# A change to a kernel

A Trainium2 kernel in raw Bass. Each change is traced through the code before it is run; then its result is given, and at the end why.

## The inputs

From the reference program:

~~~python
kernel_name = 'mk_hybrid_d1_jaxref_r4_32e7fc'
~~~

The reference program's inputs, by name, type and shape:

~~~text
L0_attn_a_x: float32 [4, 512, 512]
L0_attn_a_w_in: float32 [6144, 512]
L0_attn_a_w_out: float32 [512, 2048]
L0_attn_b_Wqa: float32 [512, 384]
L0_attn_b_Wqb: float32 [384, 2048]
L0_attn_b_Wkva: float32 [512, 192]
L0_attn_b_Wkvb: float32 [128, 3072]
L0_attn_b_Wo: float32 [2048, 512]
L0_ffn_gate_w: float32 [512, 8]
L0_ffn_w1: float32 [8, 512, 256]
L0_ffn_b1: float32 [8, 256]
L0_ffn_w2: float32 [8, 256, 512]
L0_ffn_b2: float32 [8, 512]
L0_ffn_shared_w1: float32 [512, 512]
L0_ffn_shared_b1: float32 [512]
L0_ffn_shared_w2: float32 [512, 512]
L0_ffn_shared_b2: float32 [512]
~~~

## The kernel

This version passes the check below. Parts that the changes do not touch are left out, as marked.

~~~python
from contextlib import ExitStack
import numpy as np
import concourse.bass as bass
from concourse import mybir
F32 = mybir.dt.float32
F32R = mybir.dt.float32r
BF16 = mybir.dt.bfloat16
I32 = mybir.dt.int32
U32 = mybir.dt.uint32
ALU = mybir.AluOpType
ACT = mybir.ActivationFunctionType
AX = mybir.AxisListType
P = 128
D = 512
KD = D // P
B = 4
S = 512
NT = S // P
H = 16
# ... lines 20 to 22 left out
KQ = 3
# ... lines 24 to 27 left out
TILES = B * S * 2 // P + E - 1
# ... lines 29 to 31 left out
STARTS = [0, 2 * NT, 3 * NT, TOKENS]
GROUPS = len(STARTS) - 1
GT = 2 * NT
WCOLS = 2 * (1024 + 1024)
SLOT = WCOLS + 264
HF = 256
KH = HF // P
# ... lines 39 to 42 left out
HI, LO = 0, 1
# ... lines 44 to 46 left out
S_AT = [0, 128, 384, 768]
S_COLS = 1280
def product(nc, out, hi, lo, mov_hi, mov_lo, first, last):
    nc.tensor.matmul(out, hi, mov_hi, start=first, stop=False)
    nc.tensor.matmul(out, hi, mov_lo, start=False, stop=False)
    return nc.tensor.matmul(out, lo, mov_hi, start=False, stop=last)
# ... lines 53 to 124 left out
    at = (slice(None), b, slice(None), slice(t * P, t * P + P))
# ... lines 126 to 141 left out
        last = nc.tensor.transpose(norm_bank(m, r, b, t)[:, k * P:k * P + P],
                                   normal_rows(m, r, b, t)[:, k * P:k * P + P], m.ident[:, :])
# ... lines 144 to 179 left out
def attend_tensor(nc, pe, m, a, mla, input_ready, first=nothing, after=nothing):
# ... lines 181 to 213 left out
    def output(v, slot, tiles):
        if tiles[0] == 0:
            pe.wait_ge(a.o_lo, v + 1)
        for t in tiles:
            ge(pe, a.y_added, NT * v + t - 1)
            at = slice(t * P, t * P + P)
            product(nc, m.bank[6 + t % 2][:, :], m.o[HI][:, at], m.o[LO][:, at],
                    m.wo[HI][:, slot, :], m.wo[LO][:, slot, :], True, True).then_inc(a.y_done, 1)
# ... lines 222 to 257 left out
    def project_v(s, h, b, half):
        pe.wait_ge(a.k_lo if half else a.q_lo, s + 1)
        for i in range(2):
            t = 2 * half + i
            for k in range(KD):
                if b == 0 and half == 0 and i == 0 and k % 2 == 0:
                    pe.wait_ge(a.vw_lo, h + 1 + k // 2)
                w_hi, w_lo = value_weights(m, k // 2)
# ... lines 266 to 270 left out
    def combine(s, h):
        pe.wait_ge(a.w_lo, parts * h + 3)
        pe.wait_ge(a.nope_out, s + 1)
        pe.wait_ge(a.rope_out, s + 1)
        product(nc, m.bank[3][:, :], m.w[HI][:, 576:576 + DH], m.w[LO][:, 576:576 + DH],
                m.w[HI][:, 1024:1536], m.w[LO][:, 1024:1536], True, True).then_inc(a.combined, 1)
    def step(h, odd, b, n1, n2, new=True, hook=nothing):
        s = 4 * h + b
        u, v = s - 1, s - 2
        bu, slot = (b - 1) % B, slot_of(*((h, odd) if b >= 2 else before(h, odd)))
        if mla and isinstance(h, int) and h == 0:
            input_ready(b)
        if n1:
            scores(u, bu)
        if not mla and isinstance(h, int) and h == 0:
            input_ready(b)
        if new and mla:
            project_q(s, h, odd, b)
        if n2:
            if b == 2:
                pe.wait_ge(a.wo_lo, h + 1)
            output(v, slot, (0, 1))
        if new and not mla:
            project_q(s, h, odd, b)
        hook(b, 0)
        if n1:
            turn(u)
        if new:
            project_k(s, h, odd, b)
            hook(b, 1)
            if not mla:
                if not odd:
                    project_v(s, h, b, 0)
                hook(b, 2)
            elif b == 0:
                combine(s, h)
        if n2 and mla:
            output(v, slot, (2, 3))
        if n1:
            times_v(u, *((h, odd) if b else before(h, odd)), bu)
        if n2 and not mla:
            output(v, slot, (2, 3))
        if new and not mla and not odd:
            project_v(s, h, b, 1)
        hook(b, 3)
# ... lines 316 to 321 left out
    step(H, 0, 0, True, True, new=False)
    after(1)
    step(H, 0, 1, False, True, new=False)
def split_weights(nc, act, m, a, mla, h, part, again, free=nothing):
# ... lines 326 to 342 left out
def attend_scalar(nc, act, m, a, mla, free, first=nothing, mid=nothing, after=nothing, prepare=nothing):
# ... lines 344 to 360 left out
    def exps(u, b):
        for t in range(NT):
            act.wait_ge(a.masked, NT * u + t + 1)
            at = m.s[:, S_AT[t]:S_AT[t] + (t + 1) * P]
            nc.scalar.activation(at, at, ACT.Exp, bias=m.top[:, b, t:t + 1], scale=-1.0,
                                 accum_out=m.rowsum[:, b, t:t + 1]).then_inc(a.probs_ready, 1)
# ... lines 367 to 370 left out
    def step(h, odd, b, n1, new=True, mid=None, hook=nothing):
# ... lines 372 to 441 left out
    def steps(h, odd):
        begins = isinstance(h, int) and h == 0
        for b in range(B):
            step(h, odd, b, b >= 1 or not begins, hook=first if begins else nothing,
                 mid=(lambda: mid(0)) if last_head(h) and b == B - 1 else None)
    over_heads(act, mla, steps)
    after(0)
    step(H, 0, 0, True, new=False, mid=lambda: mid(1))
    after(1)
def attend_vector(nc, dve, m, a, mla, first=nothing, mid=nothing, after=nothing):
# ... lines 452 to 459 left out
    def add_output(v, b, tiles):
        for t in tiles:
            dve.wait_ge(a.y_done, NT * v + t + 1)
            xt = m.x[:, b * NT + t, :]
            nc.vector.scalar_tensor_tensor(out=xt, in0=m.bank[6 + t % 2][:, :], scalar=m.inv[:, b, t:t + 1],
                                           in1=xt, op0=ALU.mult, op1=ALU.add).then_inc(a.y_added, 1)
# ... lines 466 to 470 left out
    def rest(out, bank, hi, done):
        return nc.vector.tensor_tensor(out, bank, hi.bitcast(F32), ALU.subtract).then_inc(done, 1)
    def step(h, odd, b, n1, n2, new=True, mid=None, hook=nothing):
        s = 4 * h + b
        u, v, bu, bv = s - 1, s - 2, (b - 1) % B, (b - 2) % B
# ... lines 476 to 498 left out
        if new:
            dve.wait_ge(a.k_hi, s + 1)
            if mla:
                rest(m.xT[LO][0:HALF, b, KQ, :], m.bank[4][0:HALF, :], m.xT[HI][0:HALF, b, KQ, :], a.k_lo)
                if b == 0:
                    dve.wait_ge(a.wo_hi, h + 1)
                    flat = m.bank[3][:, :].rearrange("p (a n) -> p a n", a=1)
# ... lines 506 to 515 left out
        if new and not mla and not odd:
            for half in range(2):
                dve.wait_ge(a.v_hi, pair_values(h, odd, b) - 2 + 2 * half)
                for other in range(2):
                    hi, lo = (values_part(part, half) for part in values_of(m, other, b))
                    rest(lo, values_bank(m, half, other), hi, a.v_lo)
        hook(b, 3)
    def steps(h, odd):
        begins = isinstance(h, int) and h == 0
        for b in range(B):
            step(h, odd, b, b >= 1 or not begins, b >= 2 or not begins, hook=first if begins else nothing,
                 mid=(lambda: mid(0)) if last_head(h) and b == B - 1 else None)
    over_heads(dve, mla, steps)
    after(0)
    step(H, 0, 0, True, True, new=False, mid=lambda: mid(1))
    after(1)
    step(H, 0, 1, False, True, new=False)
# ... lines 533 to 539 left out
    at = slice(dst[0], dst[1])
# ... lines 541 to 543 left out
def attend_gpsimd(nc, pool, m, a, mla, prepare=nothing):
    def rest_w(h, part):
        rest_weights(nc, pool, m, a, mla, h, part)
    def rest_vw(h):
        for part in range(2):
            pool.wait_ge(a.vw_hi, h + part + 1)
            hi, lo = value_weights(m, part)
# ... lines 551 to 553 left out
        at = one(odd)
        nc.gpsimd.tensor_tensor(m.wo[LO][:, at, :], m.wo_raw[:, 0:D].rearrange("p (a n) -> p a n", a=1),
                                m.wo[HI][:, at, :].bitcast(F32), ALU.subtract).then_inc(a.wo_lo, 1)
    def head(h, odd):
# ... lines 558 to 568 left out
        for b in range(B):
            s = 4 * h + b
            pool.wait_ge(a.rope_out, s + 1)
            ge(pool, a.q_lo, s)
            ge(pool, a.v_lo, s)
            if b == 0:
                pool.wait_ge(a.w_lo, 3 * (h + 1))
# ... lines 576 to 591 left out
def load_head(sp, m, a, w_dram, wo_dram, h):
    sp.dma_start(m.w_raw[:, 0:w_dram.shape[2]], w_dram[one(h), :, :].rearrange("h p n -> p (h n)")).then_inc(a.w_loaded, 16)
    sp.dma_start(m.wo_raw[:, 0:D], wo_dram[one(h), :, :].rearrange("h p n -> p (h n)")).then_inc(a.wo_loaded, 16)
def load_values(sp, m, a, wv_dram, pair):
    sp.dma_start(m.vw_raw, wv_dram[one(pair), :, :].rearrange("h p (a n) -> p (h a) n", a=2)).then_inc(a.vw_loaded, 16)
def attend_sync(nc, sp, m, a, mla, w_dram, wo_dram, wv_dram=None, prepare=nothing, after=nothing):
    def head(h, odd):
        if not (isinstance(h, int) and h == 0):
            sp.wait_ge(a.w_lo, a.parts * h)
            if not mla:
                sp.wait_ge(a.wo_lo, h)
# ... lines 603 to 619 left out
PAIRS = H // 2
PAIR_PARTS = ((0, 512), (896, 1536), (512, 896), (896, 1536))
def over_pairs(eng, steps):
    steps(0)
    with eng.Fori(1, PAIRS - 1) as p:
        steps(p)
    steps(PAIRS - 1)
def first_pair(p):
    return isinstance(p, int) and p == 0
def last_pair(p):
# ... lines 630 to 635 stand in the diff
        pe.wait_ge(a.k_lo, u + 1)
        for t in range(NT):
            out, n = scores_of(m, t)
            at = slice(t * P, t * P + P)
            product(nc, out, m.q[HI][:, at], m.q[LO][:, at], m.xT[HI][:, b, KQ, 0:n], m.xT[LO][:, b, KQ, 0:n],
                    True, True).then_inc(a.scores_done, 1)
    def turn(u):
        pe.wait_ge(a.probs_ready, NT * (u + 1))
        for group in ((0,), (1,), (3, 2)):
            col = 0
            for j in group:
                for t in range(j, NT):
                    last = nc.tensor.transpose(m.bank[min(j, 2)][:, col:col + P],
                                               m.s[:, S_AT[t] + j * P:S_AT[t] + j * P + P], m.ident[:, :])
                    col += P
            last.then_inc(a.pt_done, 1)
    def times_v(u, values):
        pe.wait_ge(a.v_lo, values)
        for j in range(NT):
            if j < 3:
                pe.wait_ge(a.pt_lo, 3 * u + j + 1)
            src, q0, n = PT_MOV[j]
            at = slice(j * DH, j * DH + DH)
# ... lines 659 to 681 stand in the diff
                           m.xT[HI][:, b, k, :], m.xT[LO][:, b, k, :], k == 0, k == KQ - 1)
        last.then_inc(a.proj_done, 1)
    def project_keys(s, b):
# ... lines 685 to 729 stand in the diff
    if part == 0:
        if first_pair(p):
            free(0)
        else:
            act.wait_ge(a.keys_done, 4 * p)
            act.wait_ge(a.proj_done, 8 * p - 1)
    if part == 1 and not first_pair(p):
        act.wait_ge(a.combined, 2 * p)
    if part == 2:
        ge(act, a.proj_done, 8 * p)
    if part == 3:
        act.wait_ge(a.wo_loaded, 16 * p + 16)
        act.wait_ge(a.combined, 2 * p + 1)
    at = slice(*PAIR_PARTS[part])
    nc.scalar.activation(m.w[HI][:, at], pair_raw(m, part), ACT.Copy).then_inc(a.w_hi, 1)
def rest_pair(nc, pool, m, a, p, part):
    pool.wait_ge(a.w_hi, 4 * p + part + 1)
    at = slice(*PAIR_PARTS[part])
    nc.gpsimd.tensor_tensor(m.w[LO][:, at], pair_raw(m, part), m.w[HI][:, at].bitcast(F32),
                            ALU.subtract).then_inc(a.w_lo, 1)
def mla_scalar(nc, act, m, a, free, mid=nothing, after=nothing):
    def exps(u, odd):
        for t in range(NT):
# ... lines 753 to 763 stand in the diff
        ahead = new and b == B - 1 and odd and not last_pair(p)
        if mid:
            mid()
        if n1:
            exps(u, 1 - odd)
        if new:
            act.wait_ge(a.proj_done, s + 1)
            nc.scalar.activation(m.qf[0:HALF, :], m.bank[3][0:HALF, :], ACT.Copy).then_inc(a.nope_out, 1)
            if ahead:
# ... lines 773 to 778 stand in the diff
            if odd:
                act.wait_ge(a.scores_done, NT * s)
            else:
                act.wait_ge(a.keys_done, 4 * p + b + 1)
            nc.scalar.activation(m.xT[HI][0:HALF, b, KQ, :], m.bank[4][HALF * odd:HALF * odd + HALF, :],
                                 ACT.Copy).then_inc(a.k_hi, 1)
# ... lines 785 to 806 stand in the diff
        for b in range(B):
            for odd in range(2):
                step(p, b, odd, b + odd > 0 or not first_pair(p),
                     mid=(lambda: mid(odd)) if last_pair(p) and b == B - 1 else None)
    over_pairs(act, steps)
    after(0)
    step(PAIRS, 0, 0, True, new=False)
    after(1)
# ... lines 815 to 831 stand in the diff
            nc.vector.tensor_tensor(m.pt_lo[:, dst:dst + n], m.bank[src][:, 0:n],
# ... lines 833 to 881 stand in the diff
            for odd in range(2):
                s = 8 * p + 2 * b + odd
# ... lines 884 to 891 stand in the diff
                if ahead:
                    pool.wait_ge(a.rope_added, s + 1)
                    rest_pair(nc, pool, m, a, p + 1, 0)
                if b == 0 and not odd and not first_pair(p):
                    pool.wait_ge(a.rope_added, s + 1)
                    rest_pair(nc, pool, m, a, p, 2)
# ... lines 898 to 911 stand in the diff
    sp.dma_start(m.wo_raw[:, 0:640], wo_dram[one(p), :, :].rearrange("h p n -> p (h n)")).then_inc(a.wo_loaded, 16)
def mla_sync(nc, sp, m, a, w_dram, wo_dram):
    def pair(p):
        if not first_pair(p):
            sp.wait_ge(a.w_lo, 4 * p)
            load_pair(sp, m, a, w_dram, wo_dram, p)
    over_pairs(sp, pair)
def prepare_sync(sp, m, wr, ws, xs_d):
    blank = m.blank.rearrange("p (r d) -> p r d", r=1).to_broadcast([P, BLOCKS // PIECES, ROW])
    blanks = [t.rearrange("(h r p) d -> h p r d", p=P, h=PIECES) for t in xs_d]
    def prepare(j):
# ... lines 923 to 926 left out
        sp.dma_start(m.raw, wr[one(j), :, :].rearrange("j p n -> p (j n)")).then_inc(m.raw_loaded, 16)
        for part in blanks:
            sp.dma_start(part[one(j), :, :, :].rearrange("h p r d -> (h p) r d"), blank).then_inc(m.filled, 16)
# ... lines 930 to 936 left out
def prepare_scalar(nc, act, m, small):
    def prepare(h, odd, part):
        act.wait_ge(m.raw_loaded, 8 * twice_piece(h, odd, part) + 16)
        nc.scalar.activation(m.prep_hi_t, m.raw, ACT.Copy).then_inc(m.prep_hi, 2)
        if isinstance(h, int) and h == 0 and part == 1:
            act.wait_ge(small, SMALL)
            nc.scalar.activation(m.gw[:, :, 0:E], m.gw_raw[:, :, :], ACT.Copy).then_inc(m.gw_split, 1)
# ... lines 944 to 960 left out
def one(i):
    return slice(i, i + 1) if isinstance(i, int) else bass.ds(i, 1)
def ge(eng, sem, value):
    if not isinstance(value, int) or value > 0:
        eng.wait_ge(sem, value)
# ... lines 966 to 1019 left out
def latent_vector(nc, dve, m, l, first, begin):
# ... lines 1021 to 1026 left out
    for b in range(B):
# ... lines 1028 to 1031 left out
        for c in range(KQ + 1):
            dve.wait_ge(l.hi, (KQ + 1) * b + c + 1)
            lo, hi = (m.xT[LO][:, b, c, :], m.xT[HI][:, b, c, :]) if c < KQ else (m.ckv[LO][:, b, :], m.ckv[HI][:, b, :])
# ... lines 1035 to 1076 left out
    bank, at = (7, 256) if b < 2 else (4, 0)
    at += (b % 2) * NT * 2 * E
    return m.bank[bank][:, at:at + NT * 2 * E]
def pick_vector(nc, dve, m, g, L, q):
    count = [CHAIN * (GROUPS * L + q)]
    then = chained(dve, g.chain, count)
    n, at = group(q)
    logits, pick1, pick2 = (t[:, 0:n, :] for t in (m.logits, m.pick1, m.pick2))
    def first_of_largest(top, pick, rank):
        then(nc.vector.tensor_reduce(top, logits, axis=AX.X, op=ALU.max))
        then(nc.vector.tensor_tensor(pick, logits, wide(top), ALU.is_equal))
        then(nc.vector.tensor_tensor(pick, pick, across(m.table[:, RAMP], n), ALU.mult))
        then(nc.vector.tensor_reduce(rank, pick, axis=AX.X, op=ALU.max))
        then(nc.vector.tensor_tensor(pick, pick, wide(rank), ALU.is_equal))
    dve.wait_ge(g.logits_done, B * L + STARTS[q + 1] // NT)
    bank, first = (7, 256) if q == 0 else (4, (q - 1) * NT * 2 * E)
# ... lines 1093 to 1098 left out
    then(nc.vector.scalar_tensor_tensor(out=logits, in0=pick1, scalar=-FLT_MAX,
                                        in1=logits, op0=ALU.mult, op1=ALU.add))
# ... lines 1101 to 1105 left out
    then = chained(dve, g.chain, count)
    dve.wait_ge(g.rank_done, GROUPS * L + q + 1)
    n, at = group(q)
# ... lines 1109 to 1120 left out
    then = chained(dve, g.gated, count)
# ... lines 1122 to 1129 left out
COUNT = slice(2 * E + 16, 2 * E + 16 + TILES)
# ... lines 1131 to 1135 left out
def tables_vector(nc, dve, m, rt, L):
    count = [TABLES * L]
    then = chained(dve, rt.tabled, count)
# ... lines 1139 to 1146 left out
    tiles = m.table[:, COUNT].rearrange("p (i a) -> p i a", a=1).to_broadcast([P, TILES, E - 1])
# ... lines 1148 to 1154 left out
    then(nc.vector.scalar_tensor_tensor(out=over[:, 1, :], in0=over[:, 0, :], scalar=float(CAP // P),
                                        in1=over[:, 1, :], op0=ALU.mult, op1=ALU.add))
# ... lines 1157 to 1164 left out
HQ_SLOT = [0, 1, 0, 1, 0, 0, 1, 0]
# ... lines 1166 to 1171 left out
def ring_count(ring, L, i):
    slot = i % ring
    uses = (TILES - slot + ring - 1) // ring
    return 16 * (uses * L + i // ring + 1)
def ffn_tensor(nc, pe, m, n, f, g, rt, a, L, tail=nothing):
# ... lines 1177 to 1191 left out
    def down(v, tiles, placed=0):
# ... lines 1193 to 1252 left out
    def input_for(i):
        pe.wait_ge(rt.xs_lo, i0 + i + 1)
        ge(pe, rt.biased, i0 + i - 1)
        if i < 2:
            pe.wait_ge(f.gelu_done, KH * (s0 + B + 1))
# ... lines 1258 to 1267 left out
    def shared_added(bank):
        pe.wait_ge(f.y_added, NT * (s0 + B) + Y_BANK.index(bank) + 1)
# ... lines 1270 to 1278 left out
    def route_down(i, slot, more=False):
# ... lines 1280 to 1284 left out
        for k in range(KH):
            at = slice(k * P, k * P + P)
            w = slot[:, 2048 + k * D:2048 + k * D + D]
            wl = slot[:, 3072 + k * D:3072 + k * D + D]
# ... lines 1289 to 1293 left out
            if more and k == KH - 1:
                input_for(i + 2)
            last = nc.tensor.matmul(out, h_lo, w, start=False, stop=k == KH - 1)
        last.then_inc(rt.y_done, 1)
        return expert
    ready(1)
    pe.wait_ge(m.gw_split, 2)
# ... lines 1301 to 1307 stand in the diff
    turn_logits(1)
    norm_tile(2, 0)
    up(1, 1, 0)
    norm_tile(2, 1)
    norm_tile(2, 2)
# ... lines 1313 to 1320 left out
    pe.wait_ge(f.gelu_done, KH * (s0 + 2))
# ... lines 1322 to 1346 left out
    before, slot, coming = None, slot_for(expert_of(0)), None
    for i in range(TILES):
# ... lines 1349 to 1360 left out
        before, slot = slot, coming
# ... lines 1362 to 1377 left out
def ffn_scalar(nc, act, m, n, f, g, rt, a, L, xs_d, root=nothing, tail=nothing):
    r, s0 = 2 * L + 1, 2 * B * L
    i0 = TILES * L
    def hidden(v, j):
        s, slot = s0 + v, HQ_SLOT[v]
        act.wait_ge(f.up_done, KH * s + j + 1)
# ... lines 1384 to 1386 left out
        nc.scalar.activation(m.hid[:, j, :], m.bank[j][:, :], ACT.Gelu,
                             bias=m.b1[:, v // B, j:j + 1]).then_inc(f.gelu_done, 1)
        act.wait_ge(f.gelu_done, KH * s + j + 1)
        if j == 0 and HQ_BEFORE[v] is not None:
            act.wait_ge(f.y_done, NT * (s0 + HQ_BEFORE[v] + 1))
# ... lines 1392 to 1394 left out
        nc.scalar.activation(m.hq[HI][:, slot, j, :], m.hid[:, j, :], ACT.Copy).then_inc(f.h_hi, 1)
    def norm_tile(b, t):
        norm_tile_scalar(nc, act, m, n, r, b, t)
    def logits(b):
        act.wait_ge(g.lt_done, B * L + b + 1)
        ge(act, g.logits_done, B * L + b - 1)
        nc.scalar.activation(m.lt[b % 2], m.bank[3][0:2 * E, :], ACT.Copy).then_inc(g.lt_out, 1)
    def tag(q):
        act.wait_ge(g.chain, CHAIN * (GROUPS * L + q) + RANKED)
        n, at = group(q)
        first = STARTS[q] % GT
        nc.scalar.activation(m.rows[q > 0][:, first:first + n, D:ROW], m.meta[:, at, :], ACT.Copy).then_inc(g.tagged, 1)
    def input_hi(i):
        act.wait_ge(rt.turned, i0 + i + 1)
        ge(act, rt.up_done, i0 + i - 1)
        nc.scalar.activation(m.xsT[HI][i % 2], m.bank[T_BANK[i % 2]][:, :], ACT.Copy).then_inc(rt.xs_hi, 1)
# ... lines 1411 to 1417 left out
        nc.scalar.activation(m.hs[:, i % 2, :], m.hs[:, i % 2, :], ACT.Gelu).then_inc(rt.gelu_done, 1)
    def hidden_hi(i):
        act.wait_ge(rt.h_turned, i0 + i + 1)
        ge(act, rt.y_done, i0 + i - 1)
        nc.scalar.activation(m.hT[HI][:, i % 2, :], m.bank[H_BANK[i % 2]][:, 0:HF], ACT.Copy).then_inc(rt.h_hi, 1)
    logits(0)
# ... lines 1424 to 1433 stand in the diff
    tag(0)
    hidden(1, 1)
    norm_tile(2, 3)
    logits(2)
    norm_tile(3, 0)
# ... lines 1439 to 1450 left out
    act.wait_ge(f.h_lo, KH * (s0 + B + 1))
    act.wait_ge(f.y_done, NT * (s0 + B))
# ... lines 1453 to 1456 left out
    for i in range(TILES):
# ... lines 1458 to 1462 left out
        if i == 3:
            act.wait_ge(g.gated, 4 * L + 1)
            nc.scalar.activation(m.gap_exp[:, :], m.gap[:, :], ACT.Exp).then_inc(g.exp_done, 1)
# ... lines 1466 to 1473 left out
def ffn_vector(nc, dve, m, n, f, g, rt, a, L, stats=nothing, start=nothing, tail=nothing):
    r, s0 = 2 * L + 1, 2 * B * L
    i0 = TILES * L
    def rest(v, j):
        slot = HQ_SLOT[v]
        dve.wait_ge(f.h_hi, KH * (s0 + v) + j + 1)
        nc.vector.tensor_tensor(m.hq[LO][:, slot, j, :], m.hid[:, j, :], m.hq[HI][:, slot, j, :].bitcast(F32),
                                ALU.subtract).then_inc(f.h_lo, 1)
    def add(v, tiles=range(NT)):
# ... lines 1483 to 1485 left out
        for t in tiles:
            dve.wait_ge(f.y_done, NT * (s0 + v) + t + 1)
            xt = m.x[:, b * NT + t, :]
            nc.vector.tensor_tensor(xt, m.bank[Y_BANK[t]][:, :], xt, ALU.add).then_inc(f.y_added, 1)
# ... lines 1490 to 1495 left out
    def mark(i):
        rows = m.xs[i % RING]
        nc.vector.tensor_scalar(m.first[:, i % 2:i % 2 + 1], rows[:, D + 1:D + 2], m.esc[:, i:i + 1], -float(B * S),
                                ALU.is_equal, ALU.mult).then_inc(rt.marked, 1)
# ... lines 1500 to 1507 left out
    def bias(i, expert):
# ... lines 1509 to 1513 left out
    def output(i, expert):
        dve.wait_ge(rt.y_done, i0 + i + 1)
        if i >= Y_RING:
            dve.wait_ge(rt.y_stored[i % Y_RING], ring_count(Y_RING, L, i - Y_RING))
        nc.vector.tensor_tensor(m.yb[i % Y_RING], m.bank[OUT_BANK[i % 2]][:, :],
                                m.b2[:, bass.ds(expert % 2, 1), :].rearrange("p a n -> p (a n)"),
                                ALU.add).then_inc(rt.y_out, 1)
# ... lines 1521 to 1565 left out
    before = None
# ... lines 1567 to 1579 left out
        before = expert
# ... lines 1581 to 1604 left out
def combine_vector(nc, dve, m, rt, L, b):
    dve.wait_ge(rt.ys_in[b], YS_LOADS[b] * (L + 1))
    for t in range(NT):
        i = NT * b + t
        c = TOKENS * L + i
        xt = m.x[:, i, :]
# ... lines 1611 to 1624 left out
def sum_gpsimd(nc, pool, m, rt, L, b):
    for t in range(NT):
        c = (TOKENS - NT) * L + NT * (b - 1) + t
        pool.wait_ge(rt.scaled, 2 * c + 2)
        first, second = (m.ys[L][b][k][t] for k in range(2))
        nc.gpsimd.tensor_tensor(first, first, second, ALU.add).then_inc(rt.summed, 1)
    pool.wait_ge(rt.summed, (TOKENS - NT) * L + NT * b)
def gather_vector(nc, dve, m, f, rt, L, b):
    dve.wait_ge(f.y_added, NT * (2 * B * L + B + b + 1))
    for t in range(NT):
        dve.wait_ge(rt.summed, (TOKENS - NT) * L + NT * (b - 1) + t + 1)
        xt = m.x[:, NT * b + t, :]
# ... lines 1637 to 1640 left out
def ffn_gpsimd(nc, pool, m, n, f, g, rt, a, L, xs_d, ys_d):
    r = 2 * L + 1
    i0 = TILES * L
    def restage(i):
# ... lines 1645 to 1647 left out
        nc.gpsimd.tensor_scalar(m.rows[0][:, i, 0:D], m.x[:, i, :], m.moments[:, b, t, 0:1], m.rstd[:, b, t:t + 1],
                                ALU.subtract, ALU.mult).then_inc(rt.restaged, 1)
    def scatter(i):
# ... lines 1651 to 1656 left out
        half = i // GT
        for k in range(2):
            nc.gpsimd.indirect_dma_start(xs_d, bass.IndirectOffsetOnAxis(ap=m.pos[:, k, i:i + 1], axis=0),
                                         m.rows[half][:, i % GT, :], None).then_inc(rt.scattered[half], 16)
# ... lines 1661 to 1665 left out
    pool.wait_ge(a.av_done, B * H)
# ... lines 1667 to 1682 left out
def ffn_sync(nc, sp, m, n, f, g, rt, a, L, ws, b1r, bs, xs_d, ys_d, between=nothing, after=nothing):
# ... lines 1684 to 1691 left out
    def load_bias(e):
        sp.dma_start(m.b1s[:, e % 2, WCOLS:WCOLS + HF], b1r[e:e + 1, :].to_broadcast([P, HF])).then_inc(rt.w_ready, 16)
        sp.dma_start(m.b2[:, e % 2, :], bs[e:e + 1, :].to_broadcast([P, D])).then_inc(rt.w_ready, 16)
# ... lines 1695 to 1698 left out
    def load_output(b):
        rows = ys_d[0:2 * B * S, :].rearrange("(k b p t) d -> k b p t d", k=2, b=B, t=NT)
        for k in range(2):
            for dst, tiles in m.ys_parts[L][b][k]:
                sp.dma_start(dst, rows[k, b, :, tiles, :]).then_inc(rt.ys_in[b], 16)
    sp.wait_ge(m.prep_stored, 32 * PIECES)
    sp.wait_ge(a.w_lo, 2 * H)
    sp.wait_ge(a.wo_lo, H)
# ... lines 1707 to 1713 stand in the diff
    sp.wait_ge(m.bias_stored, 16)
    if L:
        sp.wait_ge(rt.w_ready, 64 * E)
    sp.wait_ge(rt.scattered[0], 32 * GT * (L + 1))
    load_slot(0)
    sp.wait_ge(rt.tables_out, TABLES_OUT * (L + 1))
    sp.wait_ge(rt.scattered[1], 32 * GT * (L + 1))
    for i in range(RING):
        if i == 2:
            sp.wait_ge(f.up_done, KH * (s0 + B + 1))
# ... lines 1724 to 1728 left out
    sp.wait_ge(f.y_done, NT * (s0 + B))
    between()
    for e in range(2, E):
# ... lines 1732 to 1735 left out
        sp.wait_ge(rt.y_done, end + i0)
# ... lines 1737 to 1743 left out
    if L == 0:
        sp.wait_ge(f.up_done, KH * (s0 + 2 * B))
        after()
        sp.wait_ge(f.y_done, NT * (s0 + 2 * B))
# ... lines 1748 to 1759 left out
class AttendSems:
    def __init__(self, sem, mla):
# ... lines 1762 to 1764 left out
        self.w_lo = sem("w_lo")
        self.wo_hi = sem("wo_hi")
        self.wo_lo = sem("wo_lo")
# ... lines 1768 to 1774 left out
        self.scores_done = sem("scores_done")
        self.masked = sem("masked")
        self.probs_ready = sem("probs_ready")
        self.inverted = sem("inverted")
        self.pt_done = sem("pt_done")
        self.pt_hi = sem("pt_hi")
        self.pt_lo = sem("pt_lo")
        self.av_done = sem("av_done")
        self.o_hi = sem("o_hi")
        self.o_lo = sem("o_lo")
# ... lines 1785 to 1790 stand in the diff
            self.combined = sem("combined")
# ... lines 1792 to 1797 stand in the diff
            self.vw_hi = sem("vw_hi")
            self.vw_lo = sem("vw_lo")
class LatentSems:
    def __init__(self, sem):
        self.w_in = sem("w_in")
        self.done = sem("done")
        self.hi = sem("hi")
        self.lo = sem("lo")
# ... lines 1806 to 1808 left out
        self.rope_out = sem("rope_out")
# ... lines 1810 to 1812 left out
class GateSems:
    def __init__(self, sem):
# ... lines 1815 to 1822 left out
        self.exp_done = sem("exp_done")
class RouteSems:
    def __init__(self, sem):
# ... lines 1826 to 1841 left out
        self.y_done = sem("y_done")
# ... lines 1843 to 1847 left out
        self.combined = sem("combined")
class ExpertSems:
    def __init__(self, sem):
# ... lines 1851 to 1858 left out
        self.y_done = sem("y_done")
        self.y_added = sem("y_added")
class Buffers:
    pass
def program(nc, x_in, wa, wva, woa, wb, wob, rope, gate, b1, wr, b1r, b2r, b2s, table, out):
    with ExitStack() as ctx:
        def sb(name, shape, dt=F32):
            return ctx.enter_context(nc.sbuf_tensor(name, shape, dt))
# ... lines 1867 to 1870 left out
        def plain(name, shape):
            places[name] = (nc.sbuf_base + 31) // 32 * 32
            return sb(name, shape)
        def full(name, of, cols, dt=F32):
            return nc.alloc_sbuf_tensor_at(name, [P, cols.stop - cols.start], dt, offset=places[of] + 4 * cols.start)
# ... lines 1876 to 1887 left out
        m.wo = pair("wo", [P, 2, D])
# ... lines 1889 to 1900 left out
        m.rowsum = sb("rowsum", [P, B, NT])
        m.inv = sb("inv", [P, B, NT])
        m.stats = sb("stats", [P, B, NT, 6])
        m.moments = sb("moments", [P, B, NT, 2])
        m.var, m.root, m.rstd0, m.rstd = (sb(n, [P, B, NT]) for n in ("var", "root", "rstd0", "rstd"))
        m.newt = sb("newt", [P, B, 3, NT])
        arena = rounded("arena", [P, 2 * SLOT])
        m.slots = arena[:, :].rearrange("p (s n) -> p s n", s=2)
        m.b1s = full("b1s", "arena", slice(0, 2 * SLOT))[:, :].rearrange("p (s n) -> p s n", s=2)
        m.ckv = [arena[:, i * B * S:(i + 1) * B * S].rearrange("p (b n) -> p b n", b=B) for i in range(2)]
        m.raw_lo, m.prep_hi_t = arena[:, 6144:7168], arena[:, 7168:8192]
        m.ckv32 = m.s[:, 0:S]
        m.ctok = full("ctok", "arena", slice(4096, 6144))[:, :].rearrange("p (b n) -> p b n", b=B)
        m.raw = full("raw", "arena", slice(6144, 7168))[:, :]
        m.rope = m.raw.rearrange("p (b n) -> p b n", b=2)
        m.qf, m.ra, m.rb = (full(n, "arena", slice(7168 + i * S, 7168 + (i + 1) * S))[:, :] for i, n in enumerate(("qf", "ra", "rb")))
        m.blank = full("blank", "arena", slice(8192, 8192 + ROW))[:, :]
# ... lines 1918 to 1927 stand in the diff
        m.rows = [full(f"rows{i}", "arena", slice(i * SLOT, i * SLOT + GT * ROW))[:, :].rearrange("p (t n) -> p t n", t=GT)
                  for i in range(2)]
        m.meta = sb("meta", [P, TOKENS, ROW - D])
        m.xs = singles + [t[:, k * ROW:(k + 1) * ROW] for t in doubles for k in range(2)]
        m.yb = [full("yb0", "hq_hi", slice(1536, 2048))[:, :], full("yb1", "hq_lo", slice(1536, 2048))[:, :], m.w_raw[:, 1024:1536]]
        flat = [t[:, :, :, :].rearrange("p a k n -> p (a k n)") for t in m.hq]
        turned = full("xs_turned", "xn", slice(0, 1024), F32R)
        m.xsT = [[turned[:, 0:512], turned[:, 512:1024]], [t[:, 1024:1536] for t in m.w]]
        m.wob_flat = [full("w2b_hi", "wo_raw", slice(0, 1024), F32R), full("w2b_lo", "w_raw", slice(0, 1024), F32R)]
        m.wob = [t[:, :].rearrange("p (k n) -> p k n", k=KH) for t in m.wob_flat]
        arrived = [full(f"arrived{i}", "arena", slice(i * SLOT, i * SLOT + 4096))[:, :].rearrange("p (k t n) -> p k t n", k=2, t=NT)
                   for i in range(2)]
        late = [[full(f"arrived_{name}", name, slice(0, 2048))[:, :].rearrange("p (t n) -> p t n", t=NT) for name in names]
                for names in (("hq_hi", "hq_lo"), ("xT_hi", "xT_lo"))]
        def parts_of(k):
            return [(doubles[k][:, 0:D].rearrange("p (t n) -> p t n", t=1), slice(0, 1)),
# ... lines 1944 to 1963 left out
        m.esc, m.first, m.ids = sb("esc", [P, TILES]), sb("first", [P, 2]), sb("ids", [P, IDS], U32)
# ... lines 1965 to 1969 left out
        m.bank = [ctx.enter_context(nc.psum_tensor(f"bank{i}", [P, 512], F32)) for i in range(8)]
# ... lines 1971 to 1987 left out
        def _(sp):
# ... lines 1989 to 2006 left out
            def load_wkva():
                first = slice(512, 1024)
# ... lines 2009 to 2053 left out
        def woven_first(stats, start, tile):
            def first(b, i):
# ... lines 2056 to 2066 left out
        def woven(collect, stats, start, tile):
            def first(b, i):
# ... lines 2069 to 2081 left out
        def _(act):
# ... lines 2083 to 2086 left out
            def tiles(r):
# ... lines 2088 to 2099 left out
        def _(dve):
            def stats(r):
                def measured(b):
                    if r == 0 and b:
                        dve.wait_ge(x_loaded[b], 16)
                    norm_stats_vector(nc, dve, m, n, r, b, x0_loaded if r == b == 0 else None)
# ... lines 2106 to 2108 left out
            def both(r):
                def begun(b):
# ... lines 2111 to 2115 left out
            def tiles(r):
# ... lines 2117 to 2165 left out
def kernel(**inputs):
# ... lines 2167 to 2170 left out
    def tiles(w, cols):
# ... lines 2172 to 2218 left out
~~~

## The check

Each version is built for the chip and then run in the instruction-level simulator with its race detector on. The run must end, and the outputs must be finite and agree with the reference within bounds. A version can fail by a data race, a semaphore race, a deadlock, NaN or inf, wrong values, a read of memory that it has not written, or a refusal by the build. The simulator fills memory that was never written with NaN and refuses most reads of bytes that still belong to an earlier tile.

## Change 1, to the kernel above

~~~diff
--- before.py
+++ after.py
@@ -630,6 +630,8 @@
     return isinstance(p, int) and p == PAIRS - 1
 def pair_raw(m, part):
     return m.wo_raw[:, 0:640] if part == 3 else m.w_raw[:, PAIR_PARTS[part][0]:PAIR_PARTS[part][1]]
+def pair_out(w):
+    return 2 * (w % 2)
 def mla_tensor(nc, pe, m, a, input_ready, after=nothing):
     def scores(u, b):
         pe.wait_ge(a.q_lo, u + 1)
@@ -659,23 +661,23 @@
             last = product(nc, m.bank[5][:, q0:q0 + n], m.v[HI][:, at], m.v[LO][:, at],
                            m.pt_hi[:, src:src + n], m.pt_lo[:, src:src + n], j == 0, j == NT - 1)
         last.then_inc(a.av_done, 1)
-    def output(v, odd, tiles):
-        if tiles[0] == 0:
-            pe.wait_ge(a.o_lo, v + 1)
-        for t in tiles:
-            ge(pe, a.y_added, NT * v + t - 1)
-            at = slice(t * P, t * P + P)
-            product(nc, m.bank[6 + t % 2][:, :], m.o[HI][:, at], m.o[LO][:, at],
-                    m.wo[HI][:, odd, :], m.wo[LO][:, odd, :], True, True).then_inc(a.y_done, 1)
+    def output(w, bw, t, p):
+        if t == 0:
+            pe.wait_ge(a.o_lo, 2 * w + 2)
+            if bw == 0:
+                pe.wait_ge(a.wo_lo, 2 * p + 2)
+        ge(pe, a.y_added, NT * w + t - 1)
+        at = slice(t * P, t * P + P)
+        for odd in range(2):
+            hi, lo = m.os[pair_out(bw) + odd]
+            last = product(nc, m.bank[6 + t % 2][:, :], hi[:, at], lo[:, at],
+                           m.wo[HI][:, odd, :], m.wo[LO][:, odd, :], odd == 0, odd == 1)
+        last.then_inc(a.y_done, 1)
     def project_q(s, p, b, odd):
         if b == 0:
             pe.wait_ge(a.w_lo, 4 * p + (3 if odd else 1))
         ge(pe, a.nope_out, s)
         ge(pe, a.rope_out, s)
-        if b == 0 and odd:
-            pe.wait_ge(a.wo_lo, 2 * p + 1)
-        if b == 1 and not odd:
-            pe.wait_ge(a.wo_lo, 2 * p + 2)
         for k in range(KQ):
             at = slice(P + (KQ * odd + k) * DH, P + (KQ * odd + k + 1) * DH)
             last = product(nc, m.bank[3][:, :], m.w[HI][:, at], m.w[LO][:, at],
@@ -685,45 +687,50 @@
         ge(pe, a.k_lo, s)
         product(nc, m.bank[4][:, :], m.w[HI][:, 0:P], m.w[LO][:, 0:P],
                 m.ckv[HI][:, b, :], m.ckv[LO][:, b, :], True, True).then_inc(a.keys_done, 1)
-    def combine(s, p, odd):
+    def combine(p, odd):
         pe.wait_ge(a.w_lo, 4 * p + (4 if odd else 2))
-        pe.wait_ge(a.nope_out, s + 1)
-        pe.wait_ge(a.rope_out, s + 1)
-        product(nc, m.bank[3][:, :], m.w[HI][:, 896:1024], m.w[LO][:, 896:1024],
+        ge(pe, a.y_added, 4 * NT * p - 1 + odd)
+        product(nc, m.bank[6 + odd][:, :], m.w[HI][:, 896:1024], m.w[LO][:, 896:1024],
                 m.w[HI][:, 1024:1536], m.w[LO][:, 1024:1536], True, True).then_inc(a.combined, 1)
     def step(p, b, odd, n1, n2, new=True):
         s = 8 * p + 2 * b + odd
-        u, v = s - 1, s - 2
+        u = s - 1
         bu = b if odd else (b - 1) % B
+        w, bw, first = (4 * p + b - 1, (b - 1) % B, 0) if odd else (4 * p + b - 2, (b - 2) % B, 2)
+        joins = new and b == 1
         if first_pair(p) and not odd:
             input_ready(b)
         if n1:
             scores(u, bu)
         if new:
             project_q(s, p, b, odd)
-        if n2:
-            if b == 1:
-                pe.wait_ge(a.wo_lo, 2 * p + odd + 1)
-            output(v, odd, (0, 1))
+        if joins and odd:
+            combine(p, 1)
+        if n2 and not (joins and odd):
+            output(w, bw, first, p)
+        if new and not odd:
+            project_keys(s, b)
         if n1:
             turn(u)
-        if new and not odd:
-            project_keys(s, b)
-        if new and b == 0:
-            combine(s, p, odd)
+        if n2 and joins and odd:
+            output(w, bw, first, p)
         if n2:
-            output(v, odd, (2, 3))
+            output(w, bw, first + 1, p)
+        if joins and not odd:
+            combine(p, 0)
         if n1:
             times_v(u, 4 * p + b + odd)
     def steps(p):
         for b in range(B):
             for odd in range(2):
-                step(p, b, odd, b + odd > 0 or not first_pair(p), b > 0 or not first_pair(p))
+                begun = not first_pair(p)
+                step(p, b, odd, b + odd > 0 or begun, b >= (1 if odd else 2) or begun)
     over_pairs(pe, steps)
     after(0)
     step(PAIRS, 0, 0, True, True, new=False)
     after(1)
-    step(PAIRS, 0, 1, False, True, new=False)
+    for t in range(NT):
+        output(B * PAIRS - 1, B - 1, t, PAIRS - 1)
 def split_pair(nc, act, m, a, p, part, free=nothing):
     if part < 2:
         act.wait_ge(a.w_loaded, 16 * p + 16)
@@ -753,11 +760,24 @@
             act.wait_ge(a.masked, NT * u + t + 1)
             at = m.s[:, S_AT[t]:S_AT[t] + (t + 1) * P]
             nc.scalar.activation(at, at, ACT.Exp, bias=m.top[:, odd, t:t + 1], scale=-1.0,
-                                 accum_out=m.rowsum[:, odd, t:t + 1]).then_inc(a.probs_ready, 1)
+                                 accum_out=m.rowsum[:, odd, t:t + 1]).then_inc(a.exp_done, 1)
+        for t in range(NT):
+            if t % 2 == 0:
+                act.wait_ge(a.inverted, 2 * u + t // 2 + 1)
+            at = m.s[:, S_AT[t]:S_AT[t] + (t + 1) * P]
+            nc.scalar.activation(at, at, ACT.Copy, scale=m.inv[:, odd, t:t + 1]).then_inc(a.probs_ready, 1)
     def probs_hi(u):
         for g, (dst, n, src) in enumerate(((0, 512, 0), (512, 384, 1), (1024, 384, 2))):
             act.wait_ge(a.pt_done, 3 * u + g + 1)
             nc.scalar.activation(m.pt_hi[:, dst:dst + n], m.bank[src][:, 0:n], ACT.Copy).then_inc(a.pt_hi, 1)
+    def joined(p, odd):
+        act.wait_ge(a.combined, 2 * p + odd + 1)
+        if first_pair(p):
+            free(1)
+        else:
+            act.wait_ge(a.y_done, 4 * NT * p)
+        nc.scalar.activation(m.wo[HI][:, one(odd), :], m.bank[6 + odd][:, :].rearrange("p (a n) -> p a n", a=1),
+                             ACT.Copy).then_inc(a.wo_hi, 1)
     def step(p, b, odd, n1, new=True, mid=None):
         s = 8 * p + 2 * b + odd
         u = s - 1
@@ -773,6 +793,8 @@
                 split_pair(nc, act, m, a, p + 1, 0)
             if b == 0 and not odd and not first_pair(p):
                 split_pair(nc, act, m, a, p, 2)
+            if b == 1 and odd:
+                joined(p, 1)
         if n1:
             probs_hi(u)
         if new:
@@ -785,22 +807,16 @@
             act.wait_ge(a.nope_out, s + 1)
             act.wait_ge(a.rope_added, s + 1)
             nc.scalar.activation(m.q[HI][:, :], m.qf[:, :], ACT.Copy).then_inc(a.q_hi, 1)
-            if b == 0:
-                act.wait_ge(a.combined, 2 * p + odd + 1)
-                if first_pair(p):
-                    free(1)
-                else:
-                    act.wait_ge(a.y_done, 32 * p + 4 * odd - 4)
-                nc.scalar.activation(m.wo[HI][:, one(odd), :], m.bank[3][:, :].rearrange("p (a n) -> p a n", a=1),
-                                     ACT.Copy).then_inc(a.wo_hi, 1)
-                if not odd:
-                    split_pair(nc, act, m, a, p, 3)
+            if b == 1 and not odd:
+                joined(p, 0)
+                split_pair(nc, act, m, a, p, 3)
             if ahead:
                 split_pair(nc, act, m, a, p + 1, 1)
         if n1:
             act.wait_ge(a.av_done, u + 1)
-            ge(act, a.y_done, 4 * u)
-            nc.scalar.activation(m.o[HI][:, :], m.bank[5][:, :], ACT.Copy).then_inc(a.o_hi, 1)
+            w, slot = (4 * p + b, 0) if odd else (4 * p + b - 1, 1)
+            ge(act, a.y_done, NT * (w - 1))
+            nc.scalar.activation(m.os[pair_out(b if odd else (b - 1) % B) + slot][HI], m.bank[5][:, :], ACT.Copy).then_inc(a.o_hi, 1)
         if new and not odd:
             nc.scalar.activation(m.v[HI][:, :], m.ctok[:, b, :], ACT.Copy).then_inc(a.v_hi, 1)
     def steps(p):
@@ -815,17 +831,23 @@
 def mla_vector(nc, dve, m, a, mid=nothing, late=nothing, after=nothing):
     def mask_and_max(u, odd):
         for t in range(NT):
+            if t % 2 == 0:
+                dve.wait_ge(a.scores_done, NT * u + t + 2)
+                nc.vector.memset(m.tick[:, t // 2:t // 2 + 1], 0.0)
             out, _ = scores_of(m, t)
             n = (t + 1) * P
             nc.vector.tensor_tensor_reduce(
                 out=m.s[:, S_AT[t]:S_AT[t] + n], in0=out[:, 0:n], in1=m.mask[:, S - n:S], scale=-SCALE,
                 scalar=FLT_MAX, op0=ALU.add, op1=ALU.min, accum_out=m.top[:, odd, t:t + 1]).then_inc(a.masked, 1)
-    def add_output(v, b, odd, tiles):
-        for t in tiles:
-            dve.wait_ge(a.y_done, NT * v + t + 1)
-            xt = m.x[:, b * NT + t, :]
-            nc.vector.scalar_tensor_tensor(out=xt, in0=m.bank[6 + t % 2][:, :], scalar=m.inv[:, odd, t:t + 1],
-                                           in1=xt, op0=ALU.mult, op1=ALU.add).then_inc(a.y_added, 1)
+    def invert(u, odd):
+        for half in range(2):
+            dve.wait_ge(a.exp_done, NT * u + 2 * half + 2)
+            at = (slice(None), odd, slice(2 * half, 2 * half + 2))
+            nc.vector.reciprocal(m.inv[at], m.rowsum[at]).then_inc(a.inverted, 1)
+    def add_output(w, bw, t):
+        dve.wait_ge(a.y_done, NT * w + t + 1)
+        xt = m.x[:, bw * NT + t, :]
+        nc.vector.tensor_tensor(xt, m.bank[6 + t % 2][:, :], xt, ALU.add).then_inc(a.y_added, 1)
     def probs_lo(u):
         for g, (dst, n, src) in enumerate(((0, 512, 0), (512, 384, 1), (1024, 384, 2))):
             dve.wait_ge(a.pt_hi, 3 * u + g + 1)
@@ -833,49 +855,55 @@
                                     m.pt_hi[:, dst:dst + n].bitcast(F32), ALU.subtract).then_inc(a.pt_lo, 1)
     def rest(out, bank, hi, done):
         return nc.vector.tensor_tensor(out, bank, hi.bitcast(F32), ALU.subtract).then_inc(done, 1)
+    def join(p, odd):
+        dve.wait_ge(a.wo_hi, 2 * p + odd + 1)
+        flat = m.bank[6 + odd][:, :].rearrange("p (a n) -> p a n", a=1)
+        rest(m.wo[LO][:, one(odd), :], flat, m.wo[HI][:, one(odd), :], a.wo_lo)
     def step(p, b, odd, n1, n2, new=True, mid=None):
         s = 8 * p + 2 * b + odd
-        u, v, bv = s - 1, s - 2, (b - 1) % B
+        u = s - 1
+        w, bw, first = (4 * p + b - 1, (b - 1) % B, 0) if odd else (4 * p + b - 2, (b - 2) % B, 2)
         if mid:
-            dve.wait_ge(a.y_added, NT * (s - 2))
             mid()
         if n1:
-            dve.wait_ge(a.scores_done, NT * (u + 1))
-        if n2:
-            nc.vector.reciprocal(m.inv[:, odd, :], m.rowsum[:, odd, :]).then_inc(a.inverted, 1)
-        if n1:
             mask_and_max(u, 1 - odd)
+            invert(u, 1 - odd)
         if new:
             dve.wait_ge(a.proj_done, s + 1)
             ge(dve, a.rope_added, s)
             rotate(nc, m, m.bank[3]).then_inc(a.rope_out, 1)
+        if new and b == 1 and odd:
+            join(p, 1)
         if n2:
-            dve.wait_ge(a.inverted, v + 1)
-            add_output(v, bv, odd, (0, 1))
+            add_output(w, bw, first)
         if n1:
             probs_lo(u)
         if new:
             dve.wait_ge(a.k_hi, s + 1)
             rest(m.xT[LO][0:HALF, b, KQ, :], m.bank[4][HALF * odd:HALF * odd + HALF, :], m.xT[HI][0:HALF, b, KQ, :], a.k_lo)
         if n2:
-            add_output(v, bv, odd, (2, 3))
-        if new and b == 0:
-            dve.wait_ge(a.wo_hi, 2 * p + odd + 1)
-            flat = m.bank[3][:, :].rearrange("p (a n) -> p a n", a=1)
-            rest(m.wo[LO][:, one(odd), :], flat, m.wo[HI][:, one(odd), :], a.wo_lo)
+            add_output(w, bw, first + 1)
+        if new and b == 1 and not odd:
+            join(p, 0)
         if n1:
             dve.wait_ge(a.o_hi, u + 1)
-            rest(m.o[LO][:, :], m.bank[5][:, :], m.o[HI][:, :], a.o_lo)
+            hi, lo = m.os[pair_out(b if odd else (b - 1) % B) + (0 if odd else 1)]
+            rest(lo, m.bank[5][:, :], hi, a.o_lo)
+    def measured(p, odd):
+        dve.wait_ge(a.y_added, NT * (4 * p + odd + 1))
+        mid(odd)
     def steps(p):
         for b in range(B):
             for odd in range(2):
-                step(p, b, odd, b + odd > 0 or not first_pair(p), b > 0 or not first_pair(p),
-                     mid=(lambda: mid(odd)) if last_pair(p) and b == B - 1 else None)
+                begun = not first_pair(p)
+                step(p, b, odd, b + odd > 0 or begun, b >= (1 if odd else 2) or begun,
+                     mid=(lambda: measured(p, odd)) if last_pair(p) and b == B - 1 else None)
     over_pairs(dve, steps)
     after(0)
     step(PAIRS, 0, 0, True, True, new=False, mid=late)
     after(1)
-    step(PAIRS, 0, 1, False, True, new=False)
+    for t in range(NT):
+        add_output(B * PAIRS - 1, B - 1, t)
 def mla_gpsimd(nc, pool, m, a):
     def steps(p):
         for b in range(B):
@@ -884,8 +912,8 @@
                 pool.wait_ge(a.rope_out, s + 1)
                 ge(pool, a.q_lo, s)
                 ge(pool, a.v_lo, 4 * p + b + odd)
-                if b == 0:
-                    pool.wait_ge(a.w_lo, 4 * p + (4 if odd else 2))
+                if (b, odd) in ((0, 0), (1, 1)):
+                    pool.wait_ge(a.w_lo, 4 * p + 2 + 2 * odd)
                 nc.gpsimd.tensor_tensor(m.qf[HALF:P, :], m.ra[HALF:P, :], m.rb[HALF:P, :],
                                         ALU.add).then_inc(a.rope_added, 1)
                 ahead = b == B - 1 and odd and not last_pair(p)
@@ -898,14 +926,14 @@
                 pool.wait_ge(a.q_hi, s + 1)
                 nc.gpsimd.tensor_tensor(m.q[LO][:, :], m.qf[:, :], m.q[HI][:, :].bitcast(F32),
                                         ALU.subtract).then_inc(a.q_lo, 1)
-                if b == 0 and not odd:
-                    rest_pair(nc, pool, m, a, p, 3)
                 if ahead:
                     rest_pair(nc, pool, m, a, p + 1, 1)
                 if not odd:
                     pool.wait_ge(a.v_hi, 4 * p + b + 1)
                     nc.gpsimd.tensor_tensor(m.v[LO][:, :], m.ctok[:, b, :], m.v[HI][:, :].bitcast(F32),
                                             ALU.subtract).then_inc(a.v_lo, 1)
+                if b == 1 and not odd:
+                    rest_pair(nc, pool, m, a, p, 3)
     over_pairs(pool, steps)
 def load_pair(sp, m, a, w_dram, wo_dram, p):
     sp.dma_start(m.w_raw[:, :], w_dram[one(p), :, :].rearrange("h p n -> p (h n)")).then_inc(a.w_loaded, 16)
@@ -1301,7 +1329,7 @@
     pe.wait_ge(m.count_set, COUNT_SET)
     logits(0)
     up(0, 0, 0)
-    pe.wait_ge(a.y_added, NT * B * H)
+    pe.wait_ge(a.y_added, a.outputs)
     turn_logits(0)
     logits(1)
     up(0, 0, 1)
@@ -1424,10 +1452,12 @@
     norm_root_scalar(nc, act, m, n, r, 2)
     hidden(0, 0)
     logits(1)
+    if L:
+        act.wait_ge(a.y_done, a.outputs - NT)
     hidden(0, 1)
     norm_root_scalar(nc, act, m, n, r, 3)
     norm_tile(2, 0)
-    act.wait_ge(a.y_done, NT * B * H)
+    act.wait_ge(a.y_done, a.outputs)
     hidden(1, 0)
     norm_tile(2, 1)
     norm_tile(2, 2)
@@ -1707,7 +1737,7 @@
     load_split(sp, ws, 2 * E + 3, whole, [t[:, :] for t in m.wob_flat], f.w2b_in)
     sp.wait_ge(a.proj_done, a.projections * B * H)
     load_split(sp, ws, 2 * E, whole, [t[:, 0:1024] for t in m.w], f.w1_in)
-    sp.wait_ge(a.y_done, NT * B * H)
+    sp.wait_ge(a.y_done, a.outputs)
     load_split(sp, ws, 2 * E + 1, whole, m.wo1, f.w2_in)
     sp.wait_ge(a.av_done, B * H)
     load_split(sp, ws, 2 * E + 2, whole, (m.pt_hi[:, 0:1024], m.pt_lo[:, 0:1024]), f.w1b_in)
@@ -1785,6 +1815,7 @@
         self.y_done = sem("y_done")
         self.y_added = sem("y_added")
         self.projections = 1 if mla else 2
+        self.outputs = NT * B * (PAIRS if mla else H)
         self.parts = 2
         if mla:
             self.keys_done = sem("keys_done")
@@ -1792,6 +1823,7 @@
             self.nope_out = sem("nope_out")
             self.rope_out = sem("rope_out")
             self.rope_added = sem("rope_added")
+            self.exp_done = sem("exp_done")
         else:
             self.v_done = sem("v_done")
             self.vw_loaded = sem("vw_loaded")
@@ -1918,10 +1950,12 @@
         m.gw_raw = sb("gw_raw", [P, KD, E])
         m.gw = sb("gw", [P, KD, 2 * E], F32R)
         m.b1 = sb("b1", [P, SHARED, KH])
-        m.bias = sb("bias", [P, KH])
-        m.b2 = sb("b2", [P, 2, D])
+        m.tick = sb("tick", [P, 2])
+        m.b2 = plain("b2", [P, 2, D])
         m.vw_raw = m.ctok[:, 2:4, :]
         m.vw2 = pair("vw2", [P, ROW])
+        spare_out = [full(f"pair_out_{n}", "b2", slice(i * D, (i + 1) * D), F32R)[:, :] for i, n in enumerate(("hi", "lo"))]
+        m.os = [m.o, m.k, [t[:, 0:D] for t in m.vw2], spare_out]
         m.lt = [m.w_raw[0:2 * E, 1024:1536], m.xn[0:2 * E, 0, :]]
         singles = [full(f"row_{name}", name, slice(0, ROW))[:, :] for name in ("vw2_hi", "vw2_lo")]
         doubles = [full(f"row_{name}", name, slice(0, 2 * ROW))[:, :] for name in ("pt_hi", "pt_lo")]
~~~

### Trace

1. Hunks in order.
- `pair_out(w)`: returns `2 * (w % 2)`.
- PE `output`: one tile, both heads accumulated in `bank[6 + t % 2]`, reads `m.os`; `o_lo`, `wo_lo`, `y_added`, `y_done`.
- `project_q`: loses two `wo_lo` waits.
- PE `combine` moves to `bank[6 + odd]` at b == 1; `step` reordered; new tail.
- ACT `exps`: `exp_done`, then a Copy scaled by `m.inv`; new `joined`; `o_hi` writes `m.os`.
- DVE: per-half `scores_done` wait, memset of `m.tick`, `invert`, plain `add_output`, `join`, `measured`.
- Pool: `w_lo` wait moved, `rest_pair(..., 3)` moved.
- FFN: waits use `a.outputs`; new wait `a.outputs - NT`.
- Semaphores: `outputs`, `exp_done`.
- Buffers: `m.bias` removed, `m.tick`, `b2` plain, `m.os` over `m.o`, `m.k`, `vw2`, `b2`.

2. Counts. w = 4p+b-1 gives tiles 0,1 at the odd step; w = 4p+b-2 gives tiles 2,3 at the next even step. For p=0: (1,1) w=0 t0,1; (2,0) w=0 t2,3; (3,1) w=2 t0,1. For p=1: (0,0) w=2 t2,3; (0,1) w=3 t0,1; (1,0) w=3 t2,3; (1,1) w=4 t0,1. The tail step(8,0,0) gives w=30 t2,3, then w=31. The total is 32·4 = 128 = `NT * B * PAIRS`, so `outputs` agrees.

3. Are the `wo` weights the right pair's? w=3 (pair 0, bw=3) runs in p=1 at (0,1) and (1,0). `joined(1,0)` waits `y_done >= 16`, the end of w=3, before it writes `wo[HI]`. `output(4,0,0,1)` waits `wo_lo >= 4`, both joins of pair 1. `join` waits `wo_hi`, so the LO write follows too. Old weights survive until their last read.

4. Banks 6/7, step (p,1,0). PE: output t2 into bank 6, t3 into bank 7, then `combine(p,0)` into bank 6 after `y_added >= 16p-1`. For p=1 that is 15, the add of w=3 t2, the last reader of bank 6. `combine(p,1)` into bank 7 waits 16p, the add of t3. The next write of bank 6 is `output(4p,0,0)`, which waits `wo_lo >= 2p+2`. That follows both `join`s, each after the ACT read. For p=0 `ge` skips -1 and 0; what used banks 6/7 before `mla_tensor` is not printed. With a register p the value 16p-1 is at least 15.

5. Deadlock in (p,1,0)? ACT `joined(p,0)` sits after `q_hi` and needs `combined`. PE before `combine(p,0)` needs `probs_ready` (earlier on ACT), `y_added` for t0..t2 and `w_lo >= 4p+2`. DVE `add_output` t2 precedes `probs_lo`; t3 follows `k_hi`, which ACT issues before `joined`. PE then runs `times_v`, needing `pt_lo` and `v_lo >= 4p+1`, both earlier. ACT `v_hi` = 4p+2 follows `av_done`; pool then gives `v_lo` and `rest_pair(p,3)`, whose `w_hi` = 4p+4 came from `split_pair(p,3)` after `combined >= 2p+1`. No cycle forms.

6. `w_hi` order. Parts 0,1 come ahead, part 2 at (0,0), part 3 at (1,0): values 4p+1..4p+4, unchanged. For p=0 parts 0 to 2 come from unprinted lines. `load_pair(p)` waits `w_lo >= 4p`, now met at (p-1,1,0), ahead of `split_pair(p,0)` at (p-1,3,1).

7. Step (p,1,1). PE: scores, `project_q`, `combine(p,1)` (`w_lo >= 4p+4`, given by pool at the end of (1,0)), `turn`, outputs. ACT: `exps`, `nope_out`, `joined(p,1)`, `probs_hi`. DVE: mask, invert, rotate, `join(p,1)`, `add_output`. `combined` needs nothing later in either queue, so `wo_lo` = 2p+2 arrives before the output needs it.

8. Softmax chain. For u=0: `exp_done` 1..4, `invert` waits 2 and 4, Copy waits `inverted` 1 and 2. The Copy of tile t reads `m.s` written by exp t, ordered through `exp_done` then `inverted`. `rowsum[odd]` is rewritten at u+2, after ACT waited `inverted` of u. `inv[odd]` is rewritten after `exp_done` of u+2, which follows `masked`, `scores_done` and `turn(u)`, which waited `probs_ready`. Normalising before the product is what lets two heads share one accumulation, so the values keep their meaning.

9. Per-half mask wait. t=0 waits `scores_done >= 4u+2` while PE may still write scores 2,3. A conflict arises if tiles 0/1 share a bank with 2/3. `scores_of` is not printed; the mask's widths 128+256 fit one bank, 384 and 512 need two more, which matches banks 0..2 of `turn`. Mask writes of `m.s` follow `turn(u-1)` reads, since matmuls complete in order, as the Trainium skill's TensorE page states.

10. `m.tick` memsets. The wait attaches before the memset; the following reduce is behind it in the strict FIFO queue. Column 0 is rewritten each u, with waits chained through `inverted`, ACT and `scores_done` between. Nothing reads it. In the old code the reciprocal held this place.

11. `m.os` slots. `pair_out(b)` receives b, a Python int. u=0 (b0, even head) is written at (0,1) into slot 0; u=1 at (1,0) into slot 1; u=2,3 into slots 2,3. Output w waits `o_lo >= 2w+2`. Rewrite for w waits `y_done >= 4(w-1)`, the end of w-2, the same slots. For w=2 that is 4. At (1,0,0) of p=1: w=3, bw=3, slot 3, wait 8; `y_done` reaches 12 in that step.

12. The aliases. `m.k` and `vw2` belong to the earlier non-MLA layer and to FFN rows; `b2` to the first FFN's `output`. First MLA writes occur at u=1 to 3, after `av_done`, deep after that layer's residual is formed. Each slot is written under its `m.os` name before PE reads it. Afterwards `load_bias` rewrites `b2`, and loads into `m.xs` rewrite `vw2`; `ffn_sync` waits `a.y_done >= a.outputs` before reaching them. `b2` is [P,2,512] fp32, two 512-column halves. Where else the FFN writes `m.k` or `m.o` is not printed; the new wait `a.outputs - NT` = 124 before `hidden(0, 1)` covers w=30 (slots 0,1), and w=31 uses slots 2,3, covered by the wait for 128.

13. Removed waits. `project_q` waited `wo_lo` because `combine` used bank 3; bank 3 now has only `nope_out` and `rope_out` readers, still awaited. `project_keys` moves before `turn`; it keeps `k_lo >= s`, which follows `k_hi`, so bank 4 is free. The `mid` wait became `measured`: p=7, odd=0 waits 116, the end of w=28, added at (2,0); odd=1 waits 120, added at (3,0). Both are earlier in the queue. `late` at step(8,0,0) lost its wait for 4(s-2); in old code that covered batch 2's outputs (v up to 61). In new code w=30 (batch 2) tiles 2,3 are added in this very step, after `mid()`. If `late` reads batch 2's `m.x`, it reads before those adds. The body of `late` is not printed, and its caller is unchanged.

14. Following step 13. The old wait `y_added >= 4(s-2)` with s=64 is 248 of 256, meaning v=0..61; v=60,61 are batch 2 of pair 7. The sequence mid(0), mid(1), `late` with waits ending batches 0, 1, 2 shows `late` was guarded on batch 2 being final. Now PE needs `y_added` for w=30 from adds placed after `late`. A statistics read of batch 2 there follows add t1 of (3,1) and precedes adds t2,t3 writing the same `m.x`. If `late` waits itself on `y_added` with the old count, it never completes; if it is empty, nothing breaks.

15. `m.bias` is removed; no printed line uses it. Space change is zero: `m.tick` takes as many bytes as `m.bias` did.

16. Weighing. All printed semaphore counts balance and no cycle appears. The dropped guard before `late` is a possible fault resting on an unseen body; the change passes `late` without `measured`, and the printed lines alone show no faulty access. The riskiest new access is the `m.os` overlay on `b2`, `vw2` and `m.k`, closed by the `a.y_done, a.outputs` waits. The forecast is a pass, with a race or wrong statistics from `late` as the main risk.

Verdict before the run: it passes the check (chance of passing: 57 in 100).

### Result

The version passed the check. It also gave the right result on a Trainium2 chip.

## Why change 1 passed

A near version failed with a data race:

~~~text
RaceCondition: Serialization hazard (Pool instruction with Q7 core 4 reading SBUF partitions 64-79 then Pool instruction with Q7 core 0 reading SBUF partitions 64-79): the earlier instruction is Pool instruction #227 and engine Pool is only synchronized with Pool instructions through #226 when the current instruction issues; two Q7 cores both reading, or both writing, the same 16 SBUF partitions at the same time can corrupt data and hang the Pool engine (seen on trn2 hardware). Make the Pool engine wait for the earlier instruction's completion before it issues the current one.
Earlier instruction:
[cut]
~~~

From that version to this one:

~~~diff
--- before.py
+++ after.py
@@ -913,4 +913,6 @@
                 ge(pool, a.q_lo, s)
                 ge(pool, a.v_lo, 4 * p + b + odd)
+                if (b, odd) in ((0, 0), (1, 1)):
+                    pool.wait_ge(a.w_lo, 4 * p + 2 + 2 * odd)
                 nc.gpsimd.tensor_tensor(m.qf[HALF:P, :], m.ra[HALF:P, :], m.rb[HALF:P, :],
                                         ALU.add).then_inc(a.rope_added, 1)
~~~

The fragile spot is the Pool queue in `mla_gpsimd`. The rope add reads `m.ra[HALF:P, :]` and `m.rb[HALF:P, :]`, while `rest_pair` spans all partitions.

The deciding rule comes from the message: two Pool instructions that reach the same 16 partitions through different Q7 cores, both reading or both writing, need a completion wait. The Trainium skill's "GPSIMD Engine Reference" agrees that consecutive Pool instructions are no barrier.

Usually the instruction before the add is covered by the `q_lo` or `v_lo` wait. Two steps differ:
- At (0,0), p ≥ 1, `rest_pair` part 1 precedes it, raising `w_lo` to 4p+2.
- At (1,1), the moved part 3 precedes it, raising `w_lo` to 4p+4.

`pool.wait_ge(a.w_lo, 4 * p + 2 + 2 * odd)` waits for those counts. Upstream waits do not supply them: `project_q` waits only 4p+1 at (0,0) and no `w_lo` at b == 1. Before the change, the `if b == 0` wait on `w_lo` guarded the add.

The near version lacks the line. Pool is synchronized through #226, so #227 is likely a `rest_pair`; the message does not say which. That version on a chip: not run.

The trace in hindsight. The forecast was right. One detail is false: the waits "ending batches 0, 1, 2" in step 14 mix the new counts 116 and 120 with the old 248. The old `mid` waits were 240 and 244, which end batch 1 and the even head of batch 2 of pair 7. Steps 3 to 7, with balanced counts and no cycle, carried it, but the risk shown by the near version went untraced. Step 1 lists the Pool `w_lo` wait, steps 5 to 7 use `w_lo` only for data and progress, and step 16 ranks the `m.os` overlay as riskiest. Step 9 guessed the banks of the unprinted `scores_of`. Steps 4, 6, 12 and 15 rested partly on left-out lines, and steps 13 and 14 on the unseen `late`. The result settles the `late` doubt: the passing version showed no race, hang or wrong values, and the chip result was right.

To carry over. When a GpSimd instruction moves in its queue, find which instruction now stands directly before each one that starts at another partition, such as `[HALF:P]`.
